# A change to a kernel

A Trainium2 kernel in raw Bass. Each change is traced through the code before it is run; then its result is given, and at the end why.

## The inputs

From the reference program:

~~~python
kernel_name = 'mk_recurrent_d1_jaxref_r8_0e30f8'
~~~

The reference program's inputs, by name, type and shape:

~~~text
L0_attn_x: float32 [4, 512, 256]
L0_attn_Wq: float32 [256, 128]
L0_attn_Wk: float32 [256, 128]
L0_attn_Wkg1: float32 [256, 16]
L0_attn_Wkg2: float32 [16, 128]
L0_attn_bkg2: float32 [128]
L0_attn_Wv: float32 [256, 256]
L0_attn_Wg: float32 [256, 256]
L0_attn_bg: float32 [256]
L0_attn_Wo: float32 [256, 256]
L0_attn_ln1_w: float32 [256]
L0_attn_ln2_w: float32 [256]
L0_attn_W1: float32 [256, 704]
L0_attn_W3: float32 [256, 704]
L0_attn_W2: float32 [704, 256]
L0_ffn_router_w: float32 [16, 256]
L0_ffn_expert_bias: float32 [16]
L0_ffn_gate_proj: float32 [16, 256, 224]
L0_ffn_up_proj: float32 [16, 256, 224]
L0_ffn_down_proj: float32 [16, 224, 256]
~~~

## The kernel

This version passes the check below. Parts that the changes do not touch are left out, as marked.

~~~python
from contextlib import ExitStack
import concourse.bass as bass
from concourse import mybir
F32 = mybir.dt.float32
F32R = mybir.dt.float32r
F16 = mybir.dt.float16
I32 = mybir.dt.int32
U32 = mybir.dt.uint32
ALU = mybir.AluOpType
ACT = mybir.ActivationFunctionType
AX = mybir.AxisListType
P = 128
# ... lines 13 to 28 left out
def build_block(nc, x, Wq, Wk, Wkg1, Wkg2, bkg2, Wv, Wg, bg, Wo, ln1_w, ln2_w, W1, W3, W2,
                router_w, expert_bias, gate_proj, up_proj, down_proj, out):
    B, L, D = x.shape
    T = B * L
    NT = T // P
    TPB = L // P
    KC = D // P
    E, _, I = gate_proj.shape
    F = W1.shape[1]
    QK = Wq.shape[1]
    R = Wkg1.shape[1]
    H = 16
    KD = QK // H
    HD = D // H
    DH = HD // KC
# ... lines 44 to 56 left out
    QC, KCOL, ZC, VC, GC = 0, QK, 2 * QK, 3 * QK, 3 * QK + D
    WA = 3 * QK + 2 * D
    FT = [(c * P, min(P, F - c * P)) for c in range((F + P - 1) // P)]
    NF = len(FT)
    FULL = F // P * P
# ... lines 62 to 69 left out
    with ExitStack() as ctx:
# ... lines 71 to 91 left out
        ln1 = sb("ln1", [P, KC], F32)
        ln2 = sb("ln2", [P, KC], F32)
        bz = sb("bz", [P, 1], F32)
        bgT = sb("bgT", [P, KC], F32)
        eb = sb("eb", [P, E], F32)
        bst = sb("bst", [P, NT, 6], F32)
        mv = sb("mv", [P, NT, 2], F32)
        bz_neg = sb("bz_neg", [P, 1], F32)
# ... lines 100 to 120 left out
        w_a = sb("w_a", [P, 2, KC, WA], F16, pre)
        rw = sb("rw", [P, 2, KC, E], F16, pre)
        pre1 = ExitStack()
        wa_raw = sb("wa_raw", [P, KC, WA], F32, pre1)
        wk2 = sb("wk2", [R, QK], F32, pre1)
        wk1 = sb("wk1", [P, KC, R], F32, pre1)
        wk1T = sb("wk1T", [R, KC, P], F32, pre1)
# ... lines 128 to 170 left out
        sq = sb("sq", [P, TPB, D], F32, att)
# ... lines 172 to 176 left out
        on = sb("on", [P, TPB, D], F32, att)
        an2 = sb("an2", [P, TPB, D], F32, att)
        ghead = [sb(f"ghead{i}", [P, TPB * H], F32, att) for i in range(3)]
        grow = [sb(f"grow{i}", [P, TPB], F32, att) for i in range(4)]
# ... lines 181 to 186 left out
        sb("fill2", [P, KC * T + KC * D - UN * ROW], F32)
        xT = sb("xT", [P, 2, 2, KC, P], F16)
        y = sb("y", [P, UN, D], F32)
# ... lines 190 to 192 left out
        xback_f = sb("xback", [P, NT, D], F32)
        wd = sb("wd", [HK, E, IC, D], F32)
        sum_f = w_gu_f[:, :, :].rearrange("p e n -> p (e n)")
        turn_ps = ctx.enter_context(nc.psum_tensor("turn_ps", [P, 2, 512], F32))
        mm_ps = ctx.enter_context(nc.psum_tensor("mm_ps", [P, 4, 512], F32))
        sum_ps = ctx.enter_context(nc.psum_tensor("sum_ps", [P, 2, 512], F32))
        PS = T0, T1 = [turn_ps[:, i, :] for i in range(2)]
        M = [mm_ps[:, i, :] for i in range(4)]
        O0, O1 = [sum_ps[:, i, :] for i in range(2)]
# ... lines 202 to 208 stand in the diff
            scatter zero_row bz_neg wv_mean wv_ready dve_max vt_ready vt_out0 vt_out1 prep_done vr_in0 vr_in1
            k_bank a_bank kv_ready st_ready qs_ready gla_used oT_evac pool_turn act_turn tpo_ready sq_ready
            head_dve on_ready tpb_ready gs_ready og_ready wo_ready xb_ready ms_ready
            row_dve row_rstd an2_ready tpn_ready an2hi_ready an2lo_ready gu_ready sg_ready hf_ready w2_ready xc_ready y_zero ew_ready ewh_ready wd_in xt_ready xh_ready xe_ready eg_ready sl_ready
# ... lines 213 to 218 left out
        vt_out = [s["vt_out0"], s["vt_out1"]]
# ... lines 220 to 223 left out
        def rsqrt_newton_neg(step, r, neg_half_v, t):
            for n in range(NEWTON):
                step(nc.vector.tensor_tensor(t, r, r, ALU.mult))
                step(nc.vector.tensor_tensor(t, t, neg_half_v, ALU.mult))
                ins = nc.vector.scalar_tensor_tensor(out=r, in0=t, scalar=1.5, in1=r, op0=ALU.add, op1=ALU.mult)
                if n < NEWTON - 1:
# ... lines 230 to 254 stand in the diff
            return p + 1 if i == G0_OUT and p < B - 1 else None
        def triple(pe, out_ap, pairs):
            for n, (lhsT, rhs) in enumerate(pairs):
                last = nc.tensor.matmul(out_ap, lhsT, rhs, start=(n == 0), stop=(n == len(pairs) - 1))
            return last
        U = HD // 2
        SCATTER_FROM = 2
        TOK = lambda b: bass.ds(b * L, L)
        TILES = lambda b, i=0, n=TPB: bass.ds(b * TPB + i, n)
        pair_bc = lambda ap: ap.rearrange("p (a l) -> p a l", a=1).to_broadcast((P, 2, L))
        QUARTER = P // 4
        PER = QUARTER // H
        def value_dim(u, j):
            n = 2 * u + j
            return n // DH * DH + n % 4 * PER + n % DH // 4
# ... lines 270 to 272 left out
        def turns(eng, step_fn):
            batch = lambda i: i if 0 <= i < B else None
            for it in range(1, B + 2):
                for u in range(U):
                    step_fn(batch(it), batch(it - 1), batch(it - 2), u)
        head4 = lambda ap: ap.rearrange("p (t h) -> p t h", t=TPB)
        def attention_over(eng):
            eng.wait_ge(s["xc_ready"], 2 * B + 2)
        GROUPS = SLOT_TILES // UN
        def expert(eng, t):
            return eng.value_load(tile_expert[0:1, bass.ds(t, 1)], min_val=0, max_val=E - 1)
        PIECES = NT // 2
        TPP = NT // PIECES
        ysum = [sum_f[:, c * TPP * D:(c + 1) * TPP * D] for c in range(PIECES)]
        ysum2 = [sum_f[:, (PIECES + c) * TPP * D:(PIECES + c + 1) * TPP * D] for c in range(PIECES)]
        xback = [xback_f[:, c * TPP:(c + 1) * TPP, :].rearrange("p t d -> p (t d)") for c in range(PIECES)]
        def experts_at(c, u):
            if not isinstance(c, int):
                return ()
            e = (c - B + 2) * U + u - 1
            return (E - 2, E - 1) if e == E - 2 else (e,) if e >= 0 else ()
        block = ctx.enter_context(nc.Block())
        @block.sync
        def _(sp):
# ... lines 297 to 308 stand in the diff
                sp.dma_start(w13_raw[:, :, 2 * FULL + i * REST:2 * FULL + (i + 1) * REST],
                             w_rows[:, :, FULL:F]).then_inc(s["w13_in"], 16)
            for c in range(KC):
                sp.dma_start(wo[:, c, :], bass.AP(tensor=Wo.tensor, offset=Wo.offset + c * DH * D,
                                                      ap=[[D, DH], [HD * D, H], [1, D]])).then_inc(s["wo_in"], 16)
            nfull = F // P
            sp.dma_start(w2[:, 0:nfull, :], W2[0:nfull * P].rearrange("(c p) n -> p c n", p=P)).then_inc(s["w2_in"], 16)
            sp.dma_start(w2[HP[-1], nfull, :], W2[nfull * P:F]).then_inc(s["w2_in"], 16)
            sp.sem_inc(vt_out[0], 16)
            sp.sem_inc(vt_out[1], 16)
            def store_values(b, c):
                sp.wait_ge(s["vt_ready"], b * 2 + (c + 1))
# ... lines 321 to 329 stand in the diff
                    src = v_dram[bass.ds(b, 1), value_dim(u, j)].rearrange("b h l -> (b h) l")
                    sp.dma_start(vrep[:, u % 2, j, :], bass.AP(tensor=src.tensor, offset=src.offset,
                                                               ap=[[0, KD], [L, H], [1, L]])).then_inc(vr_in[u % 2], 16)
            for c in range(2):
# ... lines 334 to 336 left out
            for u in range(U):
                load_values((u + 2) // U, (u + 2) % U)
                for p, i in outs_at(u):
                    if i in (V0_OUT, V1_OUT):
                        store_values(p, i - V0_OUT)
            for b in range(1, B):
                for u in range(2 if b == 1 else 0, U):
                    load_values(b, u)
            sp.wait_ge(s["gla_used"], U * B + 2)
            sp.wait_ge(s["y_zero"], 16 * U)
            def load_gate_up(e):
                for i, w in enumerate((gate_proj, up_proj)):
                    sp.dma_start(gu_raw[:, e + 1, :, i * I:(i + 1) * I],
# ... lines 350 to 352 left out
            def load_down(e0, e1):
                sp.dma_start(wd[:, e0:e1, :, :].rearrange("p e i d -> p (e i) d"),
                             down_proj[e0:e1].rearrange("e (i p) d -> p (e i) d", p=HK)).then_inc(s["wd_in"], 16)
            def load_rows(g, u):
                sp.dma_start(X[:, u, :], rows_dram[bass.ds((g * UN + u) * P, P), :]).then_inc(x_in[u], 16)
            sp.wait_ge(s["tpn_ready"], KC * B)
            sp.wait_ge(s["scatter"], 16 * (NT * TOP + NPAD))
# ... lines 360 to 362 left out
            sp.wait_ge(s["gu_ready"], 2 * NF * B)
            load_down(E - 2, E)
            attention_over(sp)
            sp.dma_start(xback_f[:, :, :], xr).then_inc(s["xr_in"], 16)
            with sp.Fori(1, GROUPS) as g:
                for u in range(UN):
                    sp.wait_ge(s["y_slots"], g * UN + (u + 3))
                    load_rows(g, u)
            for i in range(2):
                sp.wait_ge(y_out[i], 16 * SLOT_TILES // 2)
            sp.wait_ge(s["eg_ready"], SLOT_TILES + 2)
            for c in range(PIECES):
                for i, dst in enumerate((ysum, ysum2)):
                    sp.dma_start(dst[c].rearrange("p (t d) -> p t d", t=TPP),
                                 y_dram[i].rearrange("(t p) d -> p t d", p=P)[:, c * TPP:(c + 1) * TPP, :])\
                        .then_inc(x_in[c], 16)
            for c in range(PIECES):
                sp.wait_ge(s["out_ready"], c + 1)
                sp.dma_start(outr[:, c * TPP:(c + 1) * TPP, :], ysum[c].rearrange("p (t d) -> p t d", t=TPP))\
                    .then_inc(s["out_done"], 16)
            sp.wait_ge(s["out_done"], 16 * PIECES)
        @block.gpsimd
        def _(pool):
# ... lines 386 to 398 left out
            step(nc.gpsimd.iota(head_i[:, :], pattern=[[-1, H]], base=H, channel_multiplier=1))
# ... lines 400 to 407 left out
            nc.gpsimd.iota(tile_no[:, :], pattern=[[1, SLOT_TILES]], base=0, channel_multiplier=0,
                           allow_small_or_imprecise_dtypes=True).then_inc(s["const_pool"], 1)
            def normed_rows(t):
                nc.gpsimd.tensor_scalar(rows[:, t, 0:D], xn[:, t, :], rsq[:, 1, t:t + 1], shift[:, 1, t:t + 1], ALU.mult,
                                        ALU.add).then_inc(s["an_ready"], 1)
            def decay_sum(p):
                pool.wait_ge(s["z_ready"], p + 1)
                nc.gpsimd.tensor_tensor(zr[:, :], zr[:, :], ze[:, :], ALU.add).then_inc(s["zs_ready"], 1)
            pool.wait_ge(s["ln_ready"], 1)
            for t in range(TPB):
# ... lines 418 to 424 stand in the diff
                pool.wait_ge(s["gla_used"], a * U + (u + 1))
                pool.sem_inc(s["pool_turn"], 1)
                nc.gpsimd.tensor_tensor(qs[:, u % 2, :, :], st[:, u % 2, :, :], pair_bc(q_sb[:, TOK(a)]),
                                        ALU.mult).then_inc(s["qs_ready"], 1)
            def mlp_weights(c, part):
                raw = w13_raw[:, c, :]
                if part == 0:
                    step(nc.gpsimd.tensor_scalar(raw, raw, ln2[:, c:c + 1], 1.0, ALU.mult, ALU.mult))
                if part == 1:
                    step(nc.gpsimd.tensor_scalar(w13[:, 0, c, :], raw, 1.0, 1.0, ALU.mult, ALU.mult))
                if part == 2:
                    step(nc.gpsimd.tensor_tensor(w13[:, 1, c, :], raw, w13[:, 0, c, :], ALU.subtract))
# ... lines 437 to 450 stand in the diff
            def scatter(n):
                for _, (t, j) in zip(range(n), scatters):
                    nc.gpsimd.indirect_dma_start(
                        rows_dram, bass.IndirectOffsetOnAxis(ap=slot_u[:, j, t:t + 1], axis=0),
                        rows[:, t, :], None).then_inc(s["scatter"], 16)
            def scatter_pads(n):
                for _, i in zip(range(n), pads):
                    nc.gpsimd.indirect_dma_start(
                        rows_dram, bass.IndirectOffsetOnAxis(ap=pad_u[:, i:i + 1], axis=0),
                        zrow[:, :], None).then_inc(s["scatter"], 16)
            def step_fn(a, b, c, u):
                if a is not None:
                    if u == 0:
                        pool.wait_ge(s["evac_act"], len(ACT_NTH) * a + ACT_NTH[Q_OUT])
# ... lines 465 to 471 left out
                if b == B - 1 and u < U // 2:
# ... lines 473 to 475 left out
            pool.wait_ge(s["pool_turn"], U * B)
# ... lines 477 to 479 left out
            def add_out(g, u):
# ... lines 481 to 483 left out
                nc.gpsimd.indirect_dma_start(
                    y_dram[u % 2], bass.IndirectOffsetOnAxis(ap=X[:, u, TOKEN_C:TOKEN_C + 1].bitcast(U32), axis=0),
# ... lines 486 to 492 left out
            for c in range(PIECES):
                pool.wait_ge(s["fin_mul"], c + 1)
                nc.gpsimd.tensor_tensor(ysum[c], ysum[c], xback[c], ALU.add).then_inc(s["out_ready"], 1)
# ... lines 496 to 526 stand in the diff
                              zrow[:, 0:w].rearrange("p (a c) -> p a c", a=1).to_broadcast((P, n, w))).then_inc(s[sem_], 16)
            def high_rows(p):
                for c in range(KC):
                    act.wait_ge(s["tp_ready"], p * KC + (c + 1))
                    if p >= 2:
                        act.wait_ge(s["proj_ready"], (p - 1) * OUTS)
                    nc.scalar.activation(anT[:, p % 2, 0, c, :], PS[c], ACT.Copy).then_inc(s["anhi_ready"], 1)
            def decay(p):
                act.wait_ge(s["zs_ready"], p + 1)
# ... lines 536 to 542 stand in the diff
                act.wait_ge(s["proj_ready"], p * OUTS + (i + 1))
                if i == Z_OUT:
                    nc.scalar.activation(zr[:, :], bank_of(p, i), ACT.Relu, scale=-1.0, bias=bz_neg[:, 0:1])
                    nc.scalar.activation(ze[:, :], bank_of(p, i), ACT.Abs, bias=bz[:, 0:1]).then_inc(s["evac_act"], 1)
                    act.wait_ge(s["evac_act"], len(ACT_NTH) * p + 1)
                    nc.scalar.activation(ze[:, :], ze[:, :], ACT.Exp, scale=-1.0).then_inc(s["act_chain"], 1)
                    act.wait_ge(s["act_chain"], p + 1)
                    nc.scalar.activation(ze[:, :], ze[:, :], ACT.Ln, bias=1.0).then_inc(s["z_ready"], 1)
                if i == K_OUT and p == 0:
                    nc.scalar.activation(K_BANK, bank_of(p, i), ACT.Copy).then_inc(s["evac_act"], 1)
                    act.sem_inc(s["k_bank"], 1)
                if i == K_OUT and p > 0:
                    nc.scalar.activation(k_sb[:, TOK(p)], bank_of(p, i), ACT.Copy).then_inc(s["evac_act"], 1)
                if i == Q_OUT:
                    nc.scalar.activation(q_sb[:, TOK(p)], bank_of(p, i), ACT.Copy).then_inc(s["evac_act"], 1)
                if i in (G0_OUT, G1_OUT):
                    c = i - G0_OUT
                    nc.scalar.activation(g_sb[:, c, TOK(p)], bank_of(p, i), ACT.Identity,
                                         bias=bgT[:, c:c + 1]).then_inc(s["evac_act"], 1)
            def fill_bank(bank, src, a, ready):
                nc.scalar.activation(bank, src[:, TOK(a)], ACT.Copy).then_inc(s[ready], 1)
            def value_half(a, half):
                act.wait_ge(s["gla_used"], a * U + (2 + (8 if half else 4)))
                wait(act, s["tpo_ready"], a * 2)
                nc.scalar.activation(oT[:, half, :], O0, ACT.Copy).then_inc(s["oT_evac"], 1)
# ... lines 568 to 574 stand in the diff
            for u in range(U):
                for p, i in outs_at(u):
                    if turned_before(p, i):
                        high_rows(turned_before(p, i))
                    take_out(p, i)
                for t in (2 * u, 2 * u + 1):
                    act.wait_ge(s["an_ready"], t + 1)
                    nc.scalar.activation(xn[:, t, :], xn[:, t, :], ACT.Identity, scale=rsq[:, 0, t:t + 1],
# ... lines 583 to 590 left out
            act.wait_ge(s["evac_act"], len(ACT_NTH) * B)
            act.wait_ge(s["a_ready"], B - 1)
# ... lines 593 to 600 left out
            def rows_high(g, u):
# ... lines 602 to 604 left out
                nc.scalar.activation(xT[:, u % 2, 0, :, :].rearrange("p c n -> p (c n)"), PS[u % 2][:, 0:KC * P],
                                     ACT.Copy).then_inc(s["xh_ready"], 1)
            def gate_silu(c, m):
                act.wait_ge(s["gu_ready"], c * 2 * NF + (2 * m + 1))
                act.wait_ge(s["hf_ready"], c * NF + (m + 1))
                nc.scalar.activation(sg[HP[m], m % 2, :], M[2 * m % NBANK][0:FT[m][1], :], ACT.Silu).then_inc(s["sg_ready"], 1)
            def step_fn(a, b, c, u):
# ... lines 612 to 616 left out
                if b is not None:
                    if u == 0:
                        wait(act, s["on_ready"], b * 2)
                        for i in range(2):
                            act.wait_ge(s["tpo_ready"], b * 2 + (i + 1))
                            nc.scalar.activation(
                                sq[:, 2 * i:2 * i + 2, :].rearrange("p t (h d) -> p t d h", d=HD),
                                PS[i].rearrange("p (t d h) -> p t d h", t=2, d=HD), ACT.Square).then_inc(s["sq_ready"], 1)
# ... lines 625 to 635 left out
                    if u == 7:
# ... lines 637 to 639 left out
                        for t in range(TPB):
                            nc.scalar.activation(an2[:, t, :], xn[:, TILES(b, t, 1), :].rearrange("p a d -> p (a d)"), ACT.Copy,
                                                 scale=grow[1][:, t:t + 1]).then_inc(s["an2_ready"], 1)
                if a is not None and u == U - 1 and a + 1 < B:
                    next_banks(a)
                if b is not None and u == 7:
                    for i in range(KC):
# ... lines 647 to 649 left out
                        nc.scalar.activation(an2T[:, 0, i, :], PS[i], ACT.Copy).then_inc(s["an2hi_ready"], 1)
# ... lines 651 to 655 left out
                for e in experts_at(c, u):
                    act.wait_ge(raw_in[e // 2], 64)
                    wait(act, s["ew_ready"], e)
                    nc.scalar.activation(w_gu[:, e, 0, :, :], gu_raw[:, e + 1, :, :], ACT.Copy).then_inc(s["ewh_ready"], 1)
            turns(act, step_fn)
            act.wait_ge(s["act_turn"], 4 * B)
# ... lines 662 to 670 left out
            def tile_rest(g, u):
# ... lines 672 to 674 left out
                nc.scalar.activation(hT[:, u % 2, :, :], M[2 + u % 2][0:HK, 0:IC * P].rearrange("p (i n) -> p i n", i=IC),
                                     ACT.Copy).then_inc(s["he_ready"], 1)
            def tile_out(g, u):
# ... lines 678 to 682 left out
                nc.scalar.activation(y[:, u, :], sum_ps[:, u % 2, 0:D], ACT.Copy, scale=X[:, u, bass.ds(e + WEIGHT_C, 1)])\
# ... lines 684 to 708 left out
        def _(dve):
            step = sem_chain(dve, s["dve_chain"], 0)
            mean, var = mv[:, :, 0], mv[:, :, 1]
            def statistics(c):
                dve.wait_ge(xq[c], 16)
                for t in range(c * TPB, (c + 1) * TPB):
                    nc.vector.bn_stats(bst[:, t, :], xn[:, t, :]).then_inc(s["stats"], 1)
            def scales(t0, t1, stats):
                ts = slice(t0, t1)
                dve.wait_ge(s["stats"], stats)
                for t in range(t0, t1):
                    nc.vector.bn_aggr(mv[:, t, :], bst[:, t, :]).then_inc(s["stats"], 1)
                dve.wait_ge(s["stats"], stats + (t1 - t0))
                nc.vector.tensor_scalar(nhalf[:, 0, ts], var[:, ts], -0.5, -0.5 * EPS, ALU.mult, ALU.add)\
                    .then_inc(s["ln_chain"], 1)
                step(nc.vector.tensor_scalar(nhalf[:, 1, ts], var[:, ts], -0.5 * (1.0 + EPS), -0.5 * EPS * EPS, ALU.mult, ALU.add))
                step(rsqrt_seed(step, rsq[:, :, ts], nhalf[:, :, ts], NEG_HALF_MAGIC))
                step(rsqrt_newton_neg(step, rsq[:, :, ts], nhalf[:, :, ts], rsq_t[:, :, ts]))
                step(nc.vector.scalar_tensor_tensor(
# ... lines 728 to 740 stand in the diff
            nc.vector.tensor_scalar(wv_mean[:, :, :], wv_mean[:, :, :], -1.0 / HD, None, ALU.mult).then_inc(s["wv_mean"], 1)
# ... lines 742 to 768 stand in the diff
                    nc.vector.tensor_tensor(anT[:, p % 2, 1, c, :], PS[c], anT[:, p % 2, 0, c, :],
                                            ALU.subtract).then_inc(s["anlo_ready"], 1)
            def take_out(p, i):
                if i not in DVE_NTH:
                    return
                dve.wait_ge(s["proj_ready"], p * OUTS + (i + 1))
                if i == LG_OUT:
                    ts = slice(p * TPB, (p + 1) * TPB)
                    nc.vector.tensor_tensor(lg[:, ts, :], bank_of(p, i)[:, 0:TPB * E].rearrange("p (t e) -> p t e", e=E),
                                            rows[:, ts, SCALE_C:SCALE_C + 1].to_broadcast((P, TPB, E)),
                                            ALU.mult).then_inc(s["evac_dve"], 1)
                if i in (V0_OUT, V1_OUT):
                    c = i - V0_OUT
                    dve.wait_ge(vt_out[c], 16 * (p + 1))
# ... lines 783 to 797 stand in the diff
            def recurrence(a, u):
                r = u % 2
                dve.wait_ge(vr_in[r], a * 16 * U + 32 * (u // 2 + 1))
                dve.wait_ge(s["st_ready"], a * 2 * U + (2 * u + 2))
# ... lines 802 to 805 left out
                yield
# ... lines 807 to 810 left out
                for j in range(2):
                    nc.vector.tensor_tensor_scan(st[:, r, j, :], A_BANK, kv[:, r, j, :], 0.0,
                                                 ALU.mult, ALU.add).then_inc(s["st_ready"], 1)
                    if j == 0:
                        yield
            FIRST = 6
# ... lines 817 to 822 stand in the diff
                    take_out(p, i)
            def recurrences_beside_routing():
                for a, u in ((0, FIRST), (0, FIRST + 1), (1, 0), (1, 1)):
                    yield from recurrence(a, u)
                    yield
            beside = recurrences_beside_routing()
            step = sem_chain(dve, s["dve_chain"], step(None), between=lambda: next(beside, None))
            dve.wait_ge(s["proj_ready"], OUTS * B)
            dve.wait_ge(s["evac_dve"], len(DVE_NTH) * B)
            step(nc.vector.tensor_tensor(lg[:, :, :], lg[:, :, :],
                                         eb[:, :].rearrange("p (a e) -> p a e", a=1).to_broadcast((P, NT, E)), ALU.add))
# ... lines 834 to 837 left out
            un = lambda ap: ap.rearrange("p (t a) -> p t a", a=1).to_broadcast((P, NT, E))
            flat = lambda ap: ap.rearrange("p t e -> p (t e)")
            nc.vector.tensor_tensor(prod[:, :, :], lg[:, :, :], un(mx[:, :]), ALU.subtract).then_inc(s["ex_in"], 1)
            v4 = m8[:, :, TOP - 1:TOP].to_broadcast((P, NT, E))
# ... lines 842 to 857 left out
            CUM = M[0][:, 0:NT * E].rearrange("p (t e) -> p t e", e=E)
            TOT = M[0][:, NT * E:2 * NT * E].rearrange("p (t e) -> p e t", e=E)
# ... lines 860 to 862 left out
            step(nc.vector.tensor_tensor(over[:, :, :], inc[:, :, NT - 1:NT].to_broadcast((P, E, NT)),
# ... lines 864 to 866 left out
            step(nc.vector.tensor_tensor(base[:, :], ntc[:, :], ntl[:, :], ALU.subtract))
# ... lines 868 to 904 left out
            for c in range(2):
                dve.wait_ge(vt_out[c], 16 * (B + 1))
            dve.sem_inc(s["hf_ready"], 2)
            dve.sem_inc(s["xc_ready"], 2)
            def split_low(c, u):
                for e in experts_at(c, u - 1):
                    dve.wait_ge(s["ewh_ready"], e + 1)
                    nc.vector.tensor_tensor(w_gu[:, e, 1, :, :], gu_raw[:, e + 1, :, :], w_gu[:, e, 0, :, :],
                                            ALU.subtract).then_inc(s["ew_ready"], 1)
            dve.sem_inc(s["xe_ready"], 2)
            def rows_out(g, u):
                dve.wait_ge(s["xh_ready"], g * UN + (u + 3))
                nc.vector.tensor_tensor(xT[:, u % 2, 1, :, :].rearrange("p c n -> p (c n)"), PS[u % 2][:, 0:KC * P],
                                        xT[:, u % 2, 0, :, :].rearrange("p c n -> p (c n)"), ALU.subtract).then_inc(s["xe_ready"], 1)
# ... lines 919 to 927 left out
            def add_mlp(c):
                for i in range(2):
                    dve.wait_ge(s["w2_ready"], c * 2 + (i + 3))
                    xt = xn[:, TILES(c, 2 * i, 2), :].rearrange("p t d -> p (t d)")
                    nc.vector.tensor_tensor(xt, M[(2 * NF - 1 + i) % NBANK], xt, ALU.add).then_inc(s["xc_ready"], 1)
            def step_fn(a, b, c, u):
# ... lines 934 to 945 left out
                if b is not None:
# ... lines 947 to 954 left out
                    if u == 3:
                        for i in range(2):
                            nc.vector.tensor_tensor(
# ... lines 958 to 960 left out
                                .to_broadcast((P, 2, HD, H)), ALU.mult).then_inc(s["on_ready"], 1)
# ... lines 962 to 973 left out
                    if u == 7:
                        for i in range(KC):
                            dve.wait_ge(s["an2hi_ready"], b * KC + (i + 1))
                            nc.vector.tensor_tensor(an2T[:, 1, i, :], PS[i], an2T[:, 0, i, :],
                                                    ALU.subtract).then_inc(s["an2lo_ready"], 1)
# ... lines 979 to 997 left out
            def hidden(g, u):
                dve.wait_ge(s["sl_ready"], g * UN + (u + 1))
                dve.wait_ge(s["ht_ready"], g * UN + (u + 1))
                nc.vector.scalar_tensor_tensor(out=h[:, u % 2, :], in0=M[u % 2][:, I:2 * I], scalar=X[:, u, SCALE_C:SCALE_C + 1],
# ... lines 1002 to 1023 left out
        def _(pe):
            pe.wait_ge(s["const_pool"], 1)
            pe.wait_ge(s["wz_in"], 48)
            for c in range(KC):
                last = nc.tensor.transpose(WK1p[:, c, :], wk1[:, c, :], ident[:, :])
            last.then_inc(s["wk1_t"], 1)
            for c in range(KC):
                last = nc.tensor.transpose(RWp[:, c, :], rw_raw[:, c * P:(c + 1) * P], ident[0:E, 0:E])
            last.then_inc(s["rw_t"], 1)
            pe.wait_ge(s["wk1_copied"], 1)
            for c in range(KC):
                last = nc.tensor.matmul(Zp[:, c, :], wk1T[:, c, :], wk2[:, :], start=True, stop=True)
# ... lines 1036 to 1038 left out
            def turn_rows(p):
                wait(pe, s["anlo_ready"], p * KC)
                for t in range(TPB):
                    pe.wait_ge(s["an_ready"], p * TPB + (t + 1))
                    for c in range(KC):
                        last = nc.tensor.transpose(PS[c][:, t * P:(t + 1) * P], rows[:, p * TPB + t, c * P:(c + 1) * P], ident[:, :])
                        if t == TPB - 1:
                            last.then_inc(s["tp_ready"], 1)
# ... lines 1047 to 1052 stand in the diff
                if q >= 0 and before in DVE_NTH:
                    pe.wait_ge(s["evac_dve"], len(DVE_NTH) * q + DVE_NTH[before])
                if i == LG_OUT:
                    for t in range(TPB):
                        last = triple(pe, bank_of(p, i)[:, t * E:(t + 1) * E],
                                      [(anT[:, p % 2, hl, c, t * P:(t + 1) * P], rw[:, wl, c, :])
                                       for c in range(KC) for hl, wl in ((0, 0), (0, 1), (1, 0))])
                else:
                    col = COLS[i]
                    last = triple(pe, bank_of(p, i),
                                  [(w_a[:, wl, c, col:col + P], anT[:, p % 2, hl, c, :])
                                   for c in range(KC) for hl, wl in ((0, 0), (0, 1), (1, 0))])
                last.then_inc(s["proj_ready"], 1)
            def read_out(a, u):
# ... lines 1067 to 1069 left out
                for j in range(2):
                    dd = value_dim(u, j) % DH
                    rows_at, off = dd // PER * QUARTER, P - H - dd % PER * H
                    last = nc.tensor.matmul(O0[rows_at:rows_at + QUARTER, :], sumk[:, off:off + QUARTER], qs[:, u % 2, j, :],
# ... lines 1074 to 1080 stand in the diff
            pe.wait_ge(s["const_dve"], 1)
            for u in range(U):
                for p, i in outs_at(u):
                    if turned_before(p, i):
                        turn_rows(turned_before(p, i))
                    project(p, i)
                if u == U - 1:
                    pe.wait_ge(s["m16_ready"], 1)
                    pe.wait_ge(s["evac_act"], len(ACT_NTH) * B)
                    sel = M16[:, :, :].rearrange("p t e -> p (t e)")
                    nc.tensor.matmul(M[0][:, 0:NT * E], before16[:, :], sel, start=True, stop=True)
                    nc.tensor.matmul(M[0][:, NT * E:2 * NT * E], ones16[:, :], sel, start=True, stop=True).then_inc(s["cum_ready"], 1)
# ... lines 1093 to 1101 left out
            def w2_products(c, u):
                if isinstance(c, int) and c == B - 1 and u == 6:
                    pe.wait_ge(s["an2lo_ready"], KC * B)
# ... lines 1105 to 1107 left out
                for t in (2 * (u - NF), 2 * (u - NF) + 1):
                    last = triple(pe, M[(2 * NF - 1 + u - NF) % NBANK][:, (t % 2) * D:(t % 2 + 1) * D],
                                  [(h_mlp[HP[m], m, t * P:(t + 1) * P], w2[HP[m], m, :]) for m in range(NF)])
                last.then_inc(s["w2_ready"], 1)
            def gate_up_mlp(c, m):
# ... lines 1113 to 1119 left out
                for i in range(1 if last else 2):
# ... lines 1121 to 1124 left out
                    col = 2 * FULL if last else i * FULL + m * P
                    triple(pe, M[(2 * m + i) % NBANK],
# ... lines 1127 to 1240 left out
~~~

## The check

Each version is built for the chip and then run in the instruction-level simulator with its race detector on. The run must end, and the outputs must be finite and agree with the reference within bounds. A version can fail by a data race, a semaphore race, a deadlock, NaN or inf, wrong values, a read of memory that it has not written, or a refusal by the build. The simulator fills memory that was never written with NaN and refuses most reads of bytes that still belong to an earlier tile.

## Change 1, to the kernel above

~~~diff
--- before.py
+++ after.py
@@ -202,7 +202,7 @@
         K_BANK, A_BANK = M[3], O1
         NBANK = 3
         s = {n: sem(n) for n in """
-            const_pool const_dve x_in0 x_in1 x_in2 x_in3 wa_in wz_in small_in stats ln_chain ln_ready
+            const_pool const_dve x_in0 x_in1 x_in2 x_in3 wqk_in wv_in wg_in wz_in ln1_in bz_in bg_in late_in stats ln_chain ln_ready
             an_ready anhi_ready anlo_ready xn_ready wk1_t wk1_copied wz_ready rw_t wprep_act wprep_dve w13_in
             wo_in w2_in tp_ready proj_ready evac_act evac_dve z_ready zs_ready
             a_ready dve_chain pool_chain act_chain exp_ready m16_ready cum_ready route_ready pads_ready ex_in
@@ -230,25 +230,28 @@
                     step(ins)
             return ins
         xq = [s[f"x_in{c}"] for c in range(B)]
-        NSMALL = 2 + 1 + KC + 1
-        NWPREP = 4 * KC + KC + 1
-        WK1p = M[1][0:R, 0:KC * P].rearrange("p (c n) -> p c n", c=KC)
-        RWp = M[2][:, 0:KC * E].rearrange("p (c n) -> p c n", c=KC)
-        Zp = M[0][:, 0:KC * QK].rearrange("p (c n) -> p c n", c=KC)
+        WK1p = M[0][0:R, 0:KC * P].rearrange("p (c n) -> p c n", c=KC)
+        RWp = O0[:, 0:KC * E].rearrange("p (c n) -> p c n", c=KC)
+        Zp = M[3][:, 0:KC * QK].rearrange("p (c n) -> p c n", c=KC)
         def hk_view(ap, from_hk):
             return ap.rearrange("p (h k) -> p k h", k=KD) if from_hk else ap.rearrange("p (k h) -> p k h", k=KD)
-        def wparts(c, part):
-            yield (w_a[:, part, c, QC:QC + 2 * QK].rearrange("p (w k h) -> p w k h", w=2, k=KD),
-                   wa_raw[:, c, QC:QC + 2 * QK].rearrange("p (w h k) -> p w k h", w=2, k=KD))
-            yield (w_a[:, part, c, VC:VC + 2 * D].rearrange("p (w d h) -> p w d h", w=2, d=HD),
-                   wa_raw[:, c, VC:VC + 2 * D].rearrange("p (w h d) -> p w d h", w=2, d=HD))
-        Z_OUT, K_OUT, V0_OUT, V1_OUT, LG_OUT, Q_OUT, G0_OUT, G1_OUT = range(8)
+        def qk_view(ap):
+            return ap.rearrange("p (w k h) -> p w k h", w=2, k=KD)
+        def qk_raw(c):
+            return wa_raw[:, c, QC:QC + 2 * QK].rearrange("p (w h k) -> p w k h", w=2, k=KD)
+        def dh_view(c, part, col):
+            return w_a[:, part, c, col:col + D].rearrange("p (d h) -> p d h", d=HD)
+        def dh_raw(c, col):
+            return wa_raw[:, c, col:col + D].rearrange("p (h d) -> p d h", d=HD)
+        V0_OUT, V1_OUT, Z_OUT, K_OUT, LG_OUT, Q_OUT, G0_OUT, G1_OUT = range(8)
+        LOW_PARTS = {V0_OUT: 2 * KC, V1_OUT: 2 * KC, Z_OUT: 3 * KC, K_OUT: 3 * KC, LG_OUT: 3 * KC + 1, Q_OUT: 4 * KC + 1,
+                     G0_OUT: 5 * KC + 1, G1_OUT: 5 * KC + 1}
         OUTS = 8
         COLS = {Z_OUT: ZC, K_OUT: KCOL, V0_OUT: VC, V1_OUT: VC + P, Q_OUT: QC, G0_OUT: GC, G1_OUT: GC + P}
         ACT_NTH = {Z_OUT: 1, K_OUT: 2, Q_OUT: 3, G0_OUT: 4, G1_OUT: 5}
         DVE_NTH = {V0_OUT: 1, V1_OUT: 2, LG_OUT: 3}
         bank_of = lambda p, i: M[(p * OUTS + i) % NBANK]
-        STEP_ENDS = [7, 11, 14, 17, 20, 24, 24, 24]
+        STEP_ENDS = [5, 9, 13, 17, 21, 24, 24, 24]
         def outs_at(u):
             return [(1 + m // OUTS, m % OUTS) for m in range(STEP_ENDS[u - 1] if u else 0, STEP_ENDS[u])]
         def turned_before(p, i):
@@ -297,12 +300,22 @@
             def load_x(c):
                 sp.dma_start(xn[:, c * TPB:(c + 1) * TPB, :], xr[:, c * TPB:(c + 1) * TPB, :]).then_inc(xq[c], 16)
             load_x(0)
-            for w, col in ((Wv, VC), (Wg, GC)):
-                sp.dma_start(wa_raw[:, :, col:col + D], w.rearrange("(c p) n -> p c n", p=P)).then_inc(s["wa_in"], 16)
+            sp.dma_start(wa_raw[:, :, VC:VC + D], Wv.rearrange("(c p) n -> p c n", p=P)).then_inc(s["wv_in"], 16)
             for w, col in ((Wq, QC), (Wk, KCOL)):
-                sp.dma_start(wa_raw[:, :, col:col + QK], w.rearrange("(c p) n -> p c n", p=P)).then_inc(s["wa_in"], 16)
-            for c in range(1, B):
+                sp.dma_start(wa_raw[:, :, col:col + QK], w.rearrange("(c p) n -> p c n", p=P)).then_inc(s["wqk_in"], 16)
+            sp.dma_start(wa_raw[:, :, GC:GC + D], Wg.rearrange("(c p) n -> p c n", p=P)).then_inc(s["wg_in"], 16)
+            load_x(1)
+            def strided(w, offset, ap):
+                return bass.AP(tensor=w.tensor, offset=w.offset + offset, ap=ap)
+            with nc.allow_non_contiguous_dma(reason="a few hundred numbers"):
+                sp.dma_start(bz[:, :], strided(bkg2, 0, [[1, KD], [KD, H], [1, 1]])).then_inc(s["bz_in"], 16)
+                for c in range(KC):
+                    sp.dma_start(bgT[:, c:c + 1], strided(bg, c * DH, [[1, DH], [HD, H], [1, 1]])).then_inc(s["bg_in"], 16)
+            for c in range(2, B):
                 load_x(c)
+            with nc.allow_non_contiguous_dma(reason="a few hundred numbers"):
+                sp.dma_start(ln2[:, :], ln2_w.rearrange("(c p) -> p c", p=P)).then_inc(s["late_in"], 16)
+                sp.dma_start(eb[:, :], expert_bias.rearrange("(a e) -> a e", a=1).to_broadcast((P, E))).then_inc(s["late_in"], 16)
             for i, w in enumerate((W1, W3)):
                 w_rows = w.rearrange("(c p) n -> p c n", p=P)
                 sp.dma_start(w13_raw[:, :, i * FULL:(i + 1) * FULL], w_rows[:, :, 0:FULL]).then_inc(s["w13_in"], 16)
@@ -321,9 +334,8 @@
                 sp.dma_start(v_dram[bass.ds(b, 1), c * DH:(c + 1) * DH].rearrange("b d h l -> (b d h) l"),
                              vt[:, c, :]).then_inc(vt_out[c], 16)
             def load_values(b, u):
-                if u == 0:
-                    for c in range(2):
-                        sp.wait_ge(vt_out[c], 16 * (b + 2))
+                if u % 4 == 0:
+                    sp.wait_ge(vt_out[u // 4], 16 * (b + 2))
                 if b > 0 or u >= 2:
                     sp.wait_ge(s["kv_ready"], b * U + (u + 1))
                 for j in range(2):
@@ -418,7 +430,7 @@
                 normed_rows(t)
             decay_sum(0)
             pool.wait_ge(s["ln_ready"], 2)
-            for t in range(TPB, NT):
+            for t in range(TPB, 2 * TPB):
                 normed_rows(t)
             def product(a, u):
                 pool.wait_ge(s["st_ready"], a * 2 * U + (2 * u + 6))
@@ -437,14 +449,19 @@
             pool.sem_inc(s["qs_ready"], 2)
             pool.wait_ge(s["evac_act"], ACT_NTH[Q_OUT])
             pool.wait_ge(s["w13_in"], 64)
-            pool.wait_ge(s["small_in"], 16 * NSMALL)
+            pool.wait_ge(s["late_in"], 32)
             for u in range(U):
                 for p, i in outs_at(u):
                     if i == Z_OUT:
                         decay_sum(p)
                 product(0, u)
-                if 1 <= u <= 3 * KC:
-                    mlp_weights((u - 1) // 3, (u - 1) % 3)
+                if u == 0:
+                    pool.wait_ge(s["ln_ready"], 3)
+                if u < 2:
+                    for t in range((u + 2) * TPB, (u + 3) * TPB):
+                        normed_rows(t)
+                else:
+                    mlp_weights((u - 2) // 3, (u - 2) % 3)
             pool.sem_inc(s["prep_done"], 1)
             scatters = iter([(t, j) for t in range(NT) for j in range(TOP)])
             pads = iter(range(NPAD))
@@ -496,31 +513,33 @@
         @block.scalar
         def _(act):
             chain = sem_chain(act, s["act_chain"], 0)
+            with nc.allow_non_contiguous_dma(reason="a few hundred numbers"):
+                act.dma_start(ln1[:, :], ln1_w.rearrange("(c p) -> p c", p=P)).then_inc(s["ln1_in"], 16)
             act.dma_start(wk1[:, :, :], Wkg1.rearrange("(c p) n -> p c n", p=P)).then_inc(s["wz_in"], 16)
             act.dma_start(wk2[:, :], Wkg2).then_inc(s["wz_in"], 16)
             act.dma_start(rw_raw[:, :], router_w).then_inc(s["wz_in"], 16)
-            with nc.allow_non_contiguous_dma(reason="a few hundred numbers"):
-                act.dma_start(ln1[:, :], ln1_w.rearrange("(c p) -> p c", p=P)).then_inc(s["small_in"], 16)
-                act.dma_start(ln2[:, :], ln2_w.rearrange("(c p) -> p c", p=P)).then_inc(s["small_in"], 16)
-                def strided(w, offset, ap):
-                    return bass.AP(tensor=w.tensor, offset=w.offset + offset, ap=ap)
-                act.dma_start(bz[:, :], strided(bkg2, 0, [[1, KD], [KD, H], [1, 1]])).then_inc(s["small_in"], 16)
-                for c in range(KC):
-                    act.dma_start(bgT[:, c:c + 1], strided(bg, c * DH, [[1, DH], [HD, H], [1, 1]])).then_inc(s["small_in"], 16)
-                act.dma_start(eb[:, :], expert_bias.rearrange("(a e) -> a e", a=1).to_broadcast((P, E))).then_inc(s["small_in"], 16)
             nc.scalar.preload_act_table_set("natural_log_exp_and_others")
-            act.wait_ge(s["wa_in"], 64)
-            act.wait_ge(s["small_in"], 16 * NSMALL)
-            act.wait_ge(s["wv_ready"], 1)
+            act.wait_ge(s["ln1_in"], 16)
+            act.wait_ge(s["wqk_in"], 32)
             for c in range(KC):
-                for out_ap, in_ap in wparts(c, 0):
-                    nc.scalar.activation(out_ap, in_ap, ACT.Copy, scale=ln1[:, c:c + 1]).then_inc(s["wprep_act"], 1)
+                nc.scalar.activation(qk_view(w_a[:, 0, c, QC:QC + 2 * QK]), qk_raw(c), ACT.Copy,
+                                     scale=ln1[:, c:c + 1]).then_inc(s["wprep_act"], 1)
             act.wait_ge(s["wz_ready"], 1)
             for c in range(KC):
                 nc.scalar.activation(hk_view(w_a[:, 0, c, ZC:ZC + QK], False), hk_view(Zp[:, c, :], True), ACT.Copy,
                                      scale=ln1[:, c:c + 1]).then_inc(s["wprep_act"], 1)
-            act.wait_ge(s["rw_t"], 1)
-            nc.scalar.activation(rw[:, 0, :, :], RWp, ACT.Copy).then_inc(s["wprep_act"], 1)
+            act.wait_ge(s["wv_ready"], 1)
+            for c in range(KC):
+                nc.scalar.activation(dh_view(c, 0, VC), dh_raw(c, VC), ACT.Copy,
+                                     scale=ln1[:, c:c + 1]).then_inc(s["wprep_act"], 1)
+            def router_high():
+                act.wait_ge(s["rw_t"], 1)
+                nc.scalar.activation(rw[:, 0, :, :], RWp, ACT.Copy).then_inc(s["wprep_act"], 1)
+            def gate_weights():
+                act.wait_ge(s["wg_in"], 16)
+                for c in range(KC):
+                    nc.scalar.activation(dh_view(c, 0, GC), dh_raw(c, GC), ACT.Copy,
+                                         scale=ln1[:, c:c + 1]).then_inc(s["wprep_act"], 1)
             def zero(rows, sem_):
                 n, w = rows.shape[0] // P, rows.shape[1]
                 act.dma_start(rows.rearrange("(n p) c -> p n c", p=P),
@@ -536,7 +555,7 @@
                 nc.scalar.activation(A_BANK if p == 0 else a_sb[:, TOK(p)], zr[:, :], ACT.Exp,
                                      scale=-1.0 / NORMALIZER).then_inc(s["a_bank"] if p == 0 else s["a_ready"], 1)
             def take_out(p, i):
-                if i == V1_OUT:
+                if i == LG_OUT:
                     decay(p)
                 if i not in ACT_NTH:
                     return
@@ -568,7 +587,10 @@
             act.sem_inc(s["oT_evac"], 2)
             act.wait_ge(s["zero_row"], 1)
             high_rows(0)
+            router_high()
+            gate_weights()
             act.wait_ge(s["bz_neg"], 1)
+            act.wait_ge(s["bg_in"], 16 * KC)
             for i in range(OUTS):
                 take_out(0, i)
             high_rows(1)
@@ -728,13 +750,17 @@
                     out=shift[:, :, ts], in0=rsq[:, :, ts], scalar=-1.0,
                     in1=mv[:, ts, 0:1].rearrange("p t a -> p a t").to_broadcast((P, 2, t1 - t0)), op0=ALU.mult, op1=ALU.mult))
                 dve.sem_inc(s["ln_ready"], 1)
+            def row_scales(t0, t1):
+                ts = slice(t0, t1)
                 step(nc.vector.tensor_tensor(ctmp[:, ts], rsq[:, 0, ts], rsq[:, 1, ts], ALU.mult))
                 step(nc.vector.scalar_tensor_tensor(
                     out=rows[:, ts, SCALE_C:SCALE_C + 1].rearrange("p t a -> p (t a)"), in0=ctmp[:, ts], scalar=-2.0,
                     in1=nhalf[:, 1, ts], op0=ALU.mult, op1=ALU.mult))
             statistics(0)
             scales(0, TPB, TPB)
-            dve.wait_ge(s["wa_in"], 64)
+            dve.wait_ge(s["wk1_t"], 1)
+            nc.vector.tensor_copy(wk1T[:, :, :], WK1p).then_inc(s["wk1_copied"], 1)
+            dve.wait_ge(s["wv_in"], 16)
             wv = wa_raw[:, :, VC:VC + D].rearrange("p c (h d) -> p c h d", d=HD)
             nc.vector.tensor_reduce(wv_mean[:, :, :], wv, AX.X, ALU.add).then_inc(s["wv_mean"], 1)
             dve.wait_ge(s["wv_mean"], 1)
@@ -742,27 +768,28 @@
             dve.wait_ge(s["wv_mean"], 2)
             nc.vector.tensor_tensor(wv, wv, wv_mean[:, :, :].rearrange("p c (h a) -> p c h a", a=1)
                                     .to_broadcast((P, KC, H, HD)), ALU.add).then_inc(s["wv_ready"], 1)
-            dve.wait_ge(s["wk1_t"], 1)
-            nc.vector.tensor_copy(wk1T[:, :, :], WK1p).then_inc(s["wk1_copied"], 1)
-            dve.wait_ge(s["small_in"], 16 * NSMALL)
-            nc.vector.tensor_scalar(bz_neg[:, :], bz[:, :], -1.0, None, ALU.mult).then_inc(s["bz_neg"], 1)
-            dve.wait_ge(s["wv_ready"], 1)
-            n = 0
-            for c in range(KC):
-                for (lo_ap, in_ap), (hi_ap, _) in zip(wparts(c, 1), wparts(c, 0)):
-                    n += 1
-                    dve.wait_ge(s["wprep_act"], n)
-                    for w in range(2):
-                        nc.vector.scalar_tensor_tensor(out=lo_ap[:, w], in0=in_ap[:, w], scalar=ln1[:, c:c + 1], in1=hi_ap[:, w],
-                                                       op0=ALU.mult, op1=ALU.subtract).then_inc(s["wprep_dve"], 1)
-            n += KC
-            dve.wait_ge(s["wprep_act"], n)
-            for c in range(KC):
-                nc.vector.scalar_tensor_tensor(out=hk_view(w_a[:, 1, c, ZC:ZC + QK], False), in0=hk_view(Zp[:, c, :], True),
-                                               scalar=ln1[:, c:c + 1], in1=hk_view(w_a[:, 0, c, ZC:ZC + QK], False),
-                                               op0=ALU.mult, op1=ALU.subtract).then_inc(s["wprep_dve"], 1)
-            dve.wait_ge(s["wprep_act"], n + 1)
-            nc.vector.tensor_tensor(rw[:, 1, :, :], RWp, rw[:, 0, :, :], ALU.subtract).then_inc(s["wprep_dve"], 1)
+            dve.wait_ge(s["ln1_in"], 16)
+            def qk_low(w):
+                for c in range(KC):
+                    dve.wait_ge(s["wprep_act"], c + 1)
+                    nc.vector.scalar_tensor_tensor(out=qk_view(w_a[:, 1, c, QC:QC + 2 * QK])[:, w], in0=qk_raw(c)[:, w],
+                                                   scalar=ln1[:, c:c + 1], in1=qk_view(w_a[:, 0, c, QC:QC + 2 * QK])[:, w],
+                                                   op0=ALU.mult, op1=ALU.subtract).then_inc(s["wprep_dve"], 1)
+            def dh_low(col, before):
+                for c in range(KC):
+                    dve.wait_ge(s["wprep_act"], before + c + 1)
+                    nc.vector.scalar_tensor_tensor(out=dh_view(c, 1, col), in0=dh_raw(c, col), scalar=ln1[:, c:c + 1],
+                                                   in1=dh_view(c, 0, col),
+                                                   op0=ALU.mult, op1=ALU.subtract).then_inc(s["wprep_dve"], 1)
+            def decay_low():
+                dve.wait_ge(s["wprep_act"], 2 * KC)
+                for c in range(KC):
+                    nc.vector.scalar_tensor_tensor(out=hk_view(w_a[:, 1, c, ZC:ZC + QK], False), in0=hk_view(Zp[:, c, :], True),
+                                                   scalar=ln1[:, c:c + 1], in1=hk_view(w_a[:, 0, c, ZC:ZC + QK], False),
+                                                   op0=ALU.mult, op1=ALU.subtract).then_inc(s["wprep_dve"], 1)
+            def router_low():
+                dve.wait_ge(s["wprep_act"], 3 * KC + 1)
+                nc.vector.tensor_tensor(rw[:, 1, :, :], RWp, rw[:, 0, :, :], ALU.subtract).then_inc(s["wprep_dve"], 1)
             def low_rows(p):
                 for c in range(KC):
                     dve.wait_ge(s["anhi_ready"], p * KC + (c + 1))
@@ -783,15 +810,24 @@
                     nc.vector.tensor_copy(vt[:, c, :], bank_of(p, i)).then_inc(s["evac_dve"], 1)
                     dve.wait_ge(s["evac_dve"], len(DVE_NTH) * p + DVE_NTH[i])
                     dve.sem_inc(s["vt_ready"], 1)
+            qk_low(1)
+            dh_low(VC, 2 * KC)
             low_rows(0)
+            decay_low()
+            router_low()
+            qk_low(0)
+            dve.wait_ge(s["bz_in"], 16)
+            nc.vector.tensor_scalar(bz_neg[:, :], bz[:, :], -1.0, None, ALU.mult).then_inc(s["bz_neg"], 1)
+            take_out(0, V0_OUT)
+            dh_low(GC, 3 * KC + 1)
+            take_out(0, V1_OUT)
+            row_scales(0, TPB)
+            take_out(0, LG_OUT)
             dve.wait_ge(s["const_pool"], 1)
             step(nc.vector.tensor_scalar(head_m[:, :], head_i[:, :], H - 1, None, ALU.bitwise_and))
             nc.vector.tensor_scalar(sumk[:, P - H:P], head_m[:, :], 0.0, KS, ALU.is_equal, ALU.mult).then_inc(s["const_dve"], 1)
-            for c in range(1, B):
-                statistics(c)
-            for i in range(OUTS):
-                take_out(0, i)
-            scales(TPB, NT, TPB + NT)
+            statistics(1)
+            scales(TPB, 2 * TPB, 3 * TPB)
             low_rows(1)
             dve.sem_inc(s["kv_ready"], 2)
             dve.sem_inc(s["st_ready"], 4)
@@ -817,6 +853,13 @@
             for u in range(FIRST):
                 for _ in recurrence(0, u):
                     pass
+                if u == 0:
+                    row_scales(TPB, 2 * TPB)
+                    statistics(2)
+                    statistics(3)
+                if u == 1:
+                    scales(2 * TPB, NT, 6 * TPB)
+                    row_scales(2 * TPB, NT)
                 for p, i in outs_at(u):
                     if turned_before(p, i):
                         low_rows(turned_before(p, i))
@@ -1047,6 +1090,8 @@
             def project(p, i):
                 if i == 0:
                     pe.wait_ge(s["anlo_ready"], (p + 1) * KC)
+                if p == 0:
+                    pe.wait_ge(s["wprep_dve"], LOW_PARTS[i])
                 q, before = divmod(p * OUTS + i - NBANK, OUTS)
                 if q >= 0 and before in ACT_NTH:
                     pe.wait_ge(s["evac_act"], len(ACT_NTH) * q + ACT_NTH[before])
@@ -1074,7 +1119,6 @@
                                             start=(dd % PER == 0), stop=(dd % PER == PER - 1), tile_position=(0, rows_at))
                 last.then_inc(s["gla_used"], 1)
             turn_rows(0)
-            pe.wait_ge(s["wprep_dve"], NWPREP)
             for i in range(OUTS):
                 project(0, i)
             turn_rows(1)
~~~

### Trace

1. Hunks in order.
- Semaphores: `wa_in`/`small_in` become `wqk_in wv_in wg_in ln1_in bz_in bg_in late_in`.
- Scratch PSUM: `WK1p` M[1]→M[0], `RWp` M[2]→O0, `Zp` M[0]→M[3]. Outputs are renumbered V0,V1,Z,K,LG,Q,G0,G1; `LOW_PARTS` is new; `STEP_ENDS` becomes [5,9,13,17,21,24,24,24].
- sync: loads are split; `bz`, `bgT`, `ln2`, `eb` move here; `load_values` waits one `vt_out` per half.
- gpsimd: tiles 8 to 15 are normed inside the loop; `mlp_weights` shifts to u=2..7.
- scalar: weight order is QK, Z, V, router, gate; `decay` moves to LG_OUT.
- vector: `row_scales` is split off; the low parts are reordered; `scales` comes in three calls.
- tensor: one `NWPREP` wait becomes `LOW_PARTS[i]` per output.

2. Sizes. Four `x_in` names give B=4. V and G each take two outputs of P, so D=256, KC=2, HD=16, DH=8, U=8. A 512-column bank per projection and `2*i:2*i+2` over tiles give L=512, TPB=4, NT=16.

3. High-part counts. `wprep_act` increments: QK 1-2, Z 3-4, V 5-6, router 7, gate 8-9. The vector waits: `qk_low` c+1 → 1,2; `dh_low(VC, 2*KC)` → 5,6; `decay_low` 4; `router_low` 7; `dh_low(GC, 3*KC+1)` → 8,9. All agree, and all the increments come from one FIFO engine.

4. Low-part counts. `wprep_dve`: `qk_low(1)` (the K half) 2, V 4, Z 6, router 7, `qk_low(0)` 9, gate 11. `LOW_PARTS`: V 4, Z and K 6, LG 7, Q 9, G 11. Each projection therefore has its low part, and through the matching `wprep_act` wait its high part as well.

5. Could scratch PSUM be overwritten before it is read? project(0,V0) writes M[0]; PE has already waited `wk1_copied`, so WK1p is consumed. Zp in M[3] is next written by ACT as K_BANK, after `proj_ready` 4; project(0,K) needs `wprep_dve` 6, after `decay_low`. RWp in O0 is next written by `read_out`; project(0,LG) precedes it on PE and needs 7, after `router_low`. M[1] and M[2] have no earlier user. A_BANK is O1, a different bank, so the bank collision rule in the Trainium skill's PSUM page is not met there.

6. Rotation. `bank_of` cycles mod 3. Z,K,Q,G0,G1 come in ACT order 1..5 and V0,V1,LG in DVE order 1..3, so the `divmod` waits still name the right evacuation. For index 8 (1,V0) the previous user is index 5, Q: evac_act 3. For index 11 (1,K) it is index 8, V0: evac_dve 4. For index 31 it is index 28, LG of p=3: evac_dve 12.

7. Small inputs whose wait was removed. `ln1`: both ACT and DVE wait `ln1_in`. `bz`: DVE waits `bz_in`, and ACT waits `bz_neg` behind it. `bgT`: ACT waits 32 from two DMAs. `ln2`: Pool waits `late_in` 32. `eb` is read by DVE with no direct wait: is that a race? Pool waits `late_in` before its loop; an_ready 9 to 16 come from inside that loop; PE `turn_rows(2)` and `turn_rows(3)` need them; DVE waits `proj_ready` at `OUTS * B` before the `eb` add. That chain orders the load before the read.

8. Weight inputs. The DVE reads of Q/K raw follow wprep_act, which follows `wqk_in` 32. The gate raw read follows wprep_act 8, after `wg_in`. V is centred after `wv_in`, then `wv_ready`, then ACT, then DVE through wprep_act 5, so the same-engine read after write also has a semaphore path.

9. Statistics counts. `statistics(0)` 4, scales(0,4,4) → 8; `statistics(1)` 12, `scales(..., 3*TPB)` waits 12 → 16; `statistics(2)` and `(3)` 24, scales waits 24 → 32. `ln_ready` reaches 3, matching Pool. `row_scales(0)` precedes take_out(0,LG); the call for tiles 4-7 comes before (1,LG), m=4, at u=0; the last call at u=1 precedes m=12 at u=2. Each result goes through `step`, whose body is left out.

10. Does the late norming deadlock? Pool u=0: decay_sum(1), product(0,0), then wait `ln_ready` 3. DVE supplies it after recurrence(0,1). That recurrence needs vrep for u=1 and visible st_ready 4, already pre-incremented; its left-out waits would concern buffer reuse, for which Pool pre-increments `qs_ready` by 2. PE reaches `turn_rows(2)` at m=6, u=1, needing an_ready 9-12, which Pool's u=0 tail gives. `turn_rows(3)` is m=14, u=3, after Pool u=1. ACT itself waits an_ready 9 only at u=4. No cycle in the printed lines.

11. Decay. ACT runs `decay(p)` at LG, after Z and K. For p=3, Z is m=18 and LG m=20, both u=4; Pool's decay_sum(3) at u=4 waits only z_ready 4 beyond earlier products. `zr` is rewritten by ACT only after its `proj_ready` wait for the next Z, and PE projects that Z only after waiting `evac_act` for G1, which ACT evacuates after the decay. Order holds.

12. Values. `value_dim` for u=0..3 covers n=0..7, dims 0..7, half 0; u=4..7 covers dims 8..15, half 1. So `vt_out[u // 4]` is the half actually read. For b=3 the target is 80: 16 initial plus four stores. p=1 stores go at SP u=0, before load_values(1,0) at u=6. vt reuse still waits `16 * (p + 1)`. (2,V0) at u=1 needs 48 from the store of (1,V0), issued after kv_ready 3 from recurrence(0,0). It flows.

13. MLP weights: (u-2)//3 for u=2..7 gives c=0,0,0,1,1,1 and parts 0,1,2 twice, complete before `prep_done`.

14. Could `wa_raw`'s space be reused while the gate part is still read? Lines 128 to 170 are left out, so what follows pre1 is unseen. Only early writers matter: vt (V0) and zr/ze may be written before `dh_low(GC)` ends. LG waits on V1's evacuation, which DVE issues after `dh_low(GC)`, so q_sb and later buffers come after it. anT was already written by ACT before the old `NWPREP` wait, with nothing holding it behind DVE's raw reads. No printed line shows vt or zr/ze aliasing wa_raw; this stays a residual risk.

15. Operands. `dh_view`/`dh_raw` are 3-D partition-first views and `qk_view(...)[:, w]` is the old slice; fp32 PSUM sources go to DVE or ACT, fp16 results to SBUF. Nothing new on GpSimd touches PSUM.

16. Weighing. Every count, bank handover and removed wait closes on a printed line. The riskiest new access is the DVE read of `eb`, closed by `dve.wait_ge(s["proj_ready"], OUTS * B)` behind Pool's `late_in` wait; next is K_BANK over Zp, closed by `pe.wait_ge(s["wprep_dve"], LOW_PARTS[i])`. The unseen overlay of wa_raw would show as a data race. The expectation is that the version passes.

Verdict before the run: it passes the check (chance of passing: 76 in 100).

### Result

The version passed the check. It also gave the right result on a Trainium2 chip.

## Why change 1 passed

A near version failed with a data race:

~~~text
PsumBankConflict: PSUM bank conflict (core 0): DVE READ(sum_ps) and the earlier PE WRITE(sum_ps) both use PSUM bank 6, partitions 0-31, and nothing orders them: the earlier instruction is PE instruction #4 and engine DVE is only synchronized with PE instructions through #2.
Prior Instruction I-4337 :  PE Matmult out=[dt.float32@sum_ps_set+272:[[1024, 128], [1, 16]]] in=[dt.float32@ident_set:[[128, 16], [1, 16]], dt.float32@rw_raw_set+128:[[256, 16], [1, 128]]] start_tensor_calc=True stop_tensor_calc=True is_transpose=True tile_size=(32, 128) tile_position=(0, 0)  update:S[rw_t]++1
[cut]
~~~

From that version to this one:

~~~diff
--- before.py
+++ after.py
@@ -231,6 +231,6 @@
             return ins
         xq = [s[f"x_in{c}"] for c in range(B)]
-        WK1p = O0[0:R, 0:KC * P].rearrange("p (c n) -> p c n", c=KC)
-        RWp = O0[:, KC * P:KC * P + KC * E].rearrange("p (c n) -> p c n", c=KC)
+        WK1p = M[0][0:R, 0:KC * P].rearrange("p (c n) -> p c n", c=KC)
+        RWp = O0[:, 0:KC * E].rearrange("p (c n) -> p c n", c=KC)
         Zp = M[3][:, 0:KC * QK].rearrange("p (c n) -> p c n", c=KC)
         def hk_view(ap, from_hk):
~~~

The easiest place to break was the preparation scratch in PSUM. PE transposes `wk1` into `WK1p`, signals `wk1_t`, then transposes `rw_raw` into `RWp` with no wait between. DVE meanwhile runs `dve.wait_ge(s["wk1_t"], 1)` and copies `WK1p` out. Nothing orders that copy against the router transposes, so the two areas must lie in different banks. `WK1p = M[0][...]` and `RWp = O0[...]` do that.

The near version put both in `O0`, at disjoint columns. Its message names bank 6, PE instruction #4 (the transpose carrying `update:S[rw_t]++1`, output offset 272 = 256 + 16), and DVE synchronized only through PE #2, which is the `wk1_t` transpose. The DVE instruction is cut from the message; it is likely the `WK1p` copy.

The deciding rule is in the message and in the Trainium skill's PSUM page: accesses by two engines to one bank and quadrant collide, even at disjoint columns. Later use of the banks is ordered: `M[0]` by `wk1_copied`, `M[3]` by `LOW_PARTS` 6 before the K projection, `O0` by 7 before the router projection. The near version on a chip: not run.

The trace in hindsight. The forecast was right. Step 5 came nearest: it closes the later reuse of `M[0]`, `M[3]` and `O0`, but does not set the `WK1p` copy against the router transposes that run beside it, which is the near version's fault. The passing version lacks that fault because the banks differ. Steps 3, 4, 6, 9 and 12 recount correctly: 2 to 11 low parts, `stats` 4, 8, 12, 16, 24, 32, `vt_out` 80. The message's offset 272 fits KC=2 from step 2 and E=16. Step 9 (`step`), step 10 (waits left out of `recurrence`) and step 14 (overlay of `wa_raw`) rested on unprinted lines; the simulator pass found no race or deadlock there, and the chip gave the right result.

To carry over. When PSUM scratch areas are moved between banks, check each engine's read of one area against writes that another engine issues right after its signal: disjoint columns in one bank and quadrant still need an order.
